# A change to a kernel

A Trainium2 kernel in raw Bass. Each change is traced through the code before it is run; then its result is given, and at the end why.

## The inputs

From the reference program:

~~~python
kernel_name = 'mk_xattn_seq_d1_seqx_r4_8824ba'
_drawn_inputs = setup_inputs
def setup_inputs(seed: int=0):
    np.random.seed(seed)
    _w = jnp.asarray
    def _rec_inputs():
        import jax
        import jax.numpy as jnp
        _rk = jax.random.key(seed)
        x = -0.000719 + 1.001 * jax.random.normal(jax.random.fold_in(_rk, 1), (8, 512, 320), jnp.float32)
        _lenS = 512 - jax.random.randint(jax.random.fold_in(_rk, 7), (8,), 0, max(1, 512 // 4) + 1, jnp.int32)
        _lenS2 = 64 - jax.random.randint(jax.random.fold_in(_rk, 8), (8,), 0, max(1, 64 // 4) + 1, jnp.int32)
        _ctx_2048P = jax.random.normal(jax.random.fold_in(_rk, 11), (8, 16, 512), jnp.float32)
        _ctx_2048c = jax.random.dirichlet(jax.random.fold_in(_rk, 511), 0.3 * jnp.ones((16,), jnp.float32), (8, 64))
        _ctx_2048t = jnp.einsum('bsk,bkd->bsd', _ctx_2048c, _ctx_2048P)
        _ctx_2048t = _ctx_2048t * jax.lax.rsqrt(jnp.mean(jnp.square(_ctx_2048t)) + 1e-12) * 0.953939
        ctx_2048 = 0.00257118 + 0.99863 * (_ctx_2048t + 0.3 * jax.random.normal(jax.random.fold_in(_rk, 611), (8, 64, 512), jnp.float32))
        fside_S_0 = jax.random.uniform(jax.random.fold_in(_rk, 12), (512,), jnp.float32, 0.0, 0.999706)
        return (x, ctx_2048, fside_S_0)
    x, ctx_2048, fside_S_0 = _rec_inputs()
    def _L0_xattn_setup():
        import jax, jax.numpy as jnp
        import numpy as np
        HEADS = 20
        NUM_TOKENS = 4
        IP_SCALE = 1.0
        SEM_SCALE = 0.5
        RESCALE = 1.0
        EPS = 1e-12
        def _l2norm(x, axis=-1):
            n = jnp.sqrt(jnp.sum(x * x, axis=axis, keepdims=True))
            return x / jnp.maximum(n, EPS)
        key = jax.random.key(seed)
        ks = jax.random.split(key, 10)
        B, S, C = (2, 256, 320)
        T, E = (81, 512)
        inp = {'hidden_states': jax.random.normal(ks[0], (B, S, C), jnp.float32), 'encoder_hidden_states': jax.random.normal(ks[1], (B, T, E), jnp.float32), 'spatial_mask': jax.random.uniform(ks[2], (S,), jnp.float32), 'W_q': jax.random.normal(ks[3], (C, C), jnp.float32) * C ** (-0.5), 'W_k': jax.random.normal(ks[4], (E, C), jnp.float32) * E ** (-0.5), 'W_v': jax.random.normal(ks[5], (E, C), jnp.float32) * E ** (-0.5), 'W_k_ip': jax.random.normal(ks[6], (E, C), jnp.float32) * E ** (-0.5), 'W_v_ip': jax.random.normal(ks[7], (E, C), jnp.float32) * E ** (-0.5), 'W_out': jax.random.normal(ks[8], (C, C), jnp.float32) * C ** (-0.5), 'b_out': jnp.zeros((C,), jnp.float32)}
        return inp
    _L0_xattn_all = _L0_xattn_setup()
    _L0_xattn_in = {k: v for k, v in _L0_xattn_all.items() if k in ('W_q', 'W_k', 'W_v', 'W_k_ip', 'W_v_ip', 'W_out', 'b_out')}
    del _L0_xattn_all
    return {'x': x, 'ctx_2048': ctx_2048, 'fside_S_0': fside_S_0, 'L0_xattn_W_q': _L0_xattn_in['W_q'], 'L0_xattn_W_k': _L0_xattn_in['W_k'], 'L0_xattn_W_v': _L0_xattn_in['W_v'], 'L0_xattn_W_k_ip': _L0_xattn_in['W_k_ip'], 'L0_xattn_W_v_ip': _L0_xattn_in['W_v_ip'], 'L0_xattn_W_out': _L0_xattn_in['W_out'], 'L0_xattn_b_out': _L0_xattn_in['b_out']}
def setup_inputs(seed=0):
    import zlib
    import numpy as np
    out = dict(_drawn_inputs(seed))
    spreads = {'L0_xattn_b_out': (0.0, 0.1)}
    factors = {}
    for name, (base, spread) in spreads.items():
        noise = np.random.default_rng([zlib.crc32(name.encode()), seed]).standard_normal(out[name].shape)
        drawn = base * np.exp(spread * noise) if base else spread * noise
        out[name] = jnp.asarray(drawn.astype(out[name].dtype))
    for name, factor in factors.items():
        out[name] = (out[name] * factor).astype(out[name].dtype)
    return out
~~~

## The kernel

This version passes the check below. Parts that the changes do not touch are left out, as marked.

~~~python
import math
from contextlib import ExitStack
import concourse.bass as bass
from concourse import mybir
F32 = mybir.dt.float32
F32R = mybir.dt.float32r
ALU = mybir.AluOpType
ACT = mybir.ActivationFunctionType
AX_X = mybir.AxisListType.X
P = 128
HEADS = 20
NIP = 4
SEM_SCALE = 0.5
EPS = 1e-12
GROUP = 4
DMA = 16
def xattn_kernel(nc, x, ctx_tokens, ip_mask, w_q, w_k, w_v, w_k_ip, w_v_ip, w_out, b_out, out):
    B, S, C = x.shape
    _, TOK, E = ctx_tokens.shape
    T = TOK - NIP
    D = C // HEADS
    SCALE = D ** -0.5
    TILES = S // P
    HALVES = TILES // 2
    HALF = 2 * P
    GROUPS = HEADS // GROUP
    UNITS = TILES * GROUPS
    GROWS = GROUP * D
    EC = E // P
    QC = -(-C // P)
    QROWS = [min(P, C - P * m) for m in range(QC)]
    PAIRS = B // 2
    NDIF = NIP - 1
    TABW = T + NDIF + D + 1
    FINW = NDIF + D + 1
    ALL_UNITS, ALL_TILES, ALL_HALVES = B * UNITS, B * TILES, B * HALVES
    XRING, YRING, SRING, ARING = 5, TILES, TILES, TILES
    ERING, TRING = 5, 4
    SLEAD, LEAD, TLEAD = 4, 3, 2
    HPC = P // D
    IPCOLS = HEADS * NDIF
    MASK_COL, ONE_COL = C + IPCOLS, C + IPCOLS + QC
    OUT_ROWS = ONE_COL + 1 - 2 * P
    KM_STEPS, GV_STEPS = GROUPS, 6
    SINGLE = ALL_TILES - TILES
    POST = [(t, 2) for t in range(0, SINGLE, 2)] + [(t, 1) for t in range(SINGLE, ALL_TILES)]
    assert TOK * 2 == P and C == 2 * P + 64 and GROWS * 2 == P and B == 8 and TILES == 4
    assert ONE_COL + 1 == QC * P
    es = ExitStack()
    with es:
        def sb(name, shape, dt=F32):
            return es.enter_context(nc.sbuf_tensor(name, shape, dt))
        def pb(name, shape):
            return es.enter_context(nc.psum_tensor(name, shape, F32))
        def sem(name):
            return es.enter_context(nc.semaphore(name))
        place_ctx = sb("place_ctx", [P, PAIRS * E])
        place_w = sb("place_w", [P, 4 * EC * C])
        place_ctxT = sb("place_ctxT", [P, 2 * EC * B * TOK])
        place_wq = sb("place_wq", [P, QC * C])
        place_used = {}
        def again(place, *shape):
            start = place_used.get(place.name, 0)
            place_used[place.name] = start + math.prod(shape)
            names = "abc"[:len(shape)]
            return place[:, start:start + math.prod(shape)].rearrange(
                f"p ({' '.join(names)}) -> p {' '.join(names)}", **dict(zip(names, shape)))
# ... lines 68 to 77 left out
        mask_sb = sb("mask_sb", [P, TILES])
# ... lines 79 to 96 left out
        u_nat = again(place_ctxT, B, C)
# ... lines 98 to 114 left out
        quad = sb("quad", [P, TILES, HEADS])
        sip = sb("sip", [P, SRING, HEADS, NDIF])
        fin = sb("fin", [P, TILES, HEADS, FINW])
        guard = again(place_ctxT, TILES, HEADS)
        quadc = again(place_ctxT, TILES, HEADS)
        rsum = again(place_ctxT, TILES, HEADS)
        lnq = again(place_ctxT, TILES, HEADS)
        rnorm = again(place_ctxT, TILES, HEADS)
        semn = again(place_wq, TILES, HEADS, NDIF)
        fused = again(place_wq, TILES, HEADS, NIP)
        ipmax = again(place_ctxT, TILES, HEADS)
        ipd = again(place_wq, TILES, HEADS, NIP)
        ipe = again(place_ctxT, TILES, HEADS, NIP)
        ipsum = again(place_ctxT, TILES, HEADS)
        iprec = again(place_ctxT, TILES, HEADS)
        ipw = sb("ipw", [P, TILES, HEADS])
        mixed = sb("mixed", [P, ARING, QC * P])
        attnT = sb("attnT", [P, QC * P], F32R)
        attnT_low = sb("attnT_low", [P, QC * P], F32R)
        y_sb = again(place_w, YRING, C)
        sc_ps = pb("sc_ps", [P, 2, 512])
        et_ps = pb("et_ps", [P, 2, 512])
        gv_ps = pb("gv_ps", [P, 2, 512])
        mi_ps = pb("mi_ps", [P, 2, 512])
        BANKS = [sc_ps[:, 0, :], sc_ps[:, 1, :], et_ps[:, 0, :], et_ps[:, 1, :], gv_ps[:, 0, :], gv_ps[:, 1, :]]
        in_ctx, in_wk, in_wq, in_wv = [sem(f"in_ctx{q}") for q in range(PAIRS)], sem("in_wk"), sem("in_wq"), sem("in_wv")
        in_wkip, in_wvip, in_wo, in_ip = sem("in_wkip"), sem("in_wvip"), sem("in_wo"), sem("in_ip")
        in_mask = sem("in_mask")
        in_x = [sem(f"in_x{n}") for n in range(XRING)]
        y_stored = [sem(f"y_stored{n}") for n in range(YRING)]
        consts_step, ident_made, consts_made, zeros_made = (
            sem("consts_step"), sem("ident_made"), sem("consts_made"), sem("zeros_made"))
        pre_ctxT, pre_k, pre_v, pre_ipn, pre_g, pre_vip, pre_u = (
# ... lines 148 to 166 left out
        scores_done, max_done, exp_done = sem("scores_done"), sem("max_done"), sem("exp_done")
        eT_done, eT_copied = sem("eT_done"), sem("eT_copied")
        gv_done, quad_done, fin_copied = sem("gv_done"), sem("quad_done"), sem("fin_copied")
        guard_made, quadc_made, rsum_made = sem("guard_made"), sem("quadc_made"), sem("rsum_made")
        lnq_made = sem("lnq_made")
        rnorm_made, semn_made, fused_made = sem("rnorm_made"), sem("semn_made"), sem("fused_made")
        attn_made, ipmax_made, ipd_made, ipe_made = (
            sem("attn_made"), sem("ipmax_made"), sem("ipd_made"), sem("ipe_made"))
        ipsum_made, iprec_made, ipw_made, pip_made = (
            sem("ipsum_made"), sem("iprec_made"), sem("ipw_made"), sem("pip_made"))
        attnT_done, attnT_hi, attnT_lo, out_done, y_made = (
            sem("attnT_done"), sem("attnT_hi"), sem("attnT_lo"), sem("out_done"), sem("y_made"))
        last_done, last_hi, last_lo = sem("last_done"), sem("last_hi"), sem("last_lo")
        LAST_ATTN, LAST_IP, LAST_OUT = BANKS[0], BANKS[1][:, 0:P], BANKS[2][:, 0:C]
        last_attnT, last_attnT_low = xh[:].rearrange("p c t -> p (c t)"), xl[:].rearrange("p c t -> p (c t)")
        out_t = out.rearrange("b (t p) c -> (b t) p c", p=P)
        def x_half(half):
            return x.rearrange("b (h t p) c -> (b h) p t c", p=P, t=2)[half]
        def q_lo_at(m, half):
            return q_lo, m + 1 if half == 0 else QC + half
        def q_copied_at(m, half):
            return q_copied, (QC - 1) * (half - 1) + m + 1
        def q_split_at(m, half):
            return q_split, (QC - 1) * (half - 1) + m + 1
        def post_at(u, after):
            for g, (t, n) in enumerate(POST):
                if GROUPS * (t + n) + after == u:
                    return g
            return None
        def ring(g):
            t, n = POST[g]
            return slice(t % TILES, t % TILES + n)
        def post_of(t):
            return t // 2 if t < SINGLE else SINGLE // 2 + t - SINGLE
        HALF_UNITS = UNITS // HALVES
        MISC = {}
        for h in range(ALL_HALVES):
            if h + 1 < ALL_HALVES:
                for n, hu in enumerate((0, 3, 5)):
                    MISC[HALF_UNITS * h + hu] = ("q", n, h + 1)
            if h + 2 < ALL_HALVES:
                for n, hu in enumerate((7, 8)):
                    MISC[HALF_UNITS * h + hu] = ("x", n, h + 2)
        for t in range(0, SINGLE, 2):
            at = HALF_UNITS * (t // 2 + 1) + 9
            MISC[at], MISC[at + 2] = ("at", 0, t), ("o", 0, t)
            at += 5 if t + 2 < SINGLE else 3
            MISC[at], MISC[at + 2] = ("at", 0, t + 1), ("o", 0, t + 1)
        for t, at in zip(range(SINGLE, ALL_TILES - 1), (5, 9, 14)):
            MISC[ALL_UNITS - HALF_UNITS + at], MISC[ALL_UNITS - HALF_UNITS + at + 2] = ("at", 0, t), ("o", 0, t)
        def misc_task(u):
            return MISC.get(u, ("", 0, 0))
        MISC_ORDER = [("x", 0, 0), ("x", 1, 0), ("q", 0, 0), ("q", 1, 0), ("q", 2, 0), ("v", 0, 0), ("x", 0, 1), ("x", 1, 1)]
        MISC_ORDER += [misc_task(u) for u in range(ALL_UNITS + UNITS) if misc_task(u)[0]]
        def misc_bank(task):
            return MISC_ORDER.index(task) % 2
        def bank_released(task):
            at = MISC_ORDER.index(task) - 2
            if at < 0:
                return None
            kind, n, index = MISC_ORDER[at]
            by_pool = kind == "q" and index > 0 and n < QC - 1
            return {"x": (xT_lo, 2 * index + n + 1), "q": q_copied_at(n, index) if by_pool else q_lo_at(n, index), "v": (v_copied, PAIRS),
                    "at": (attnT_lo, index + 1), "o": (y_made, index + 1)}[kind]
        K_BANKS, U_BANKS = (5, 4, 3), (3, 4, 5, 3, 4)
        def u_batch(u):
            b, s = divmod(u, UNITS)
            return b if s == 12 and b < B else None
        block = es.enter_context(nc.Block())
        @block.sync
        def _(sp):
            for q in range(PAIRS):
                sp.dma_start(ctx_nat[:, q, :], ctx_tokens.rearrange("(q b) t e -> q (b t) e", b=2)[q]).then_inc(in_ctx[q], DMA)
                if q == 0:
                    sp.dma_start(ip_nat[:], ctx_tokens[:, T:TOK, :]).then_inc(in_ip, DMA)
            sp.dma_start(x_nat[:, 0], x_half(0)).then_inc(in_x[0], DMA)
            sp.dma_start(wv, w_v.rearrange("(c p) n -> p c n", p=P)).then_inc(in_wv, DMA)
            sp.dma_start(wk, w_k.rearrange("(c p) n -> p c n", p=P)).then_inc(in_wk, DMA)
            sp.dma_start(wkip, w_k_ip.rearrange("(c p) n -> p c n", p=P)).then_inc(in_wkip, DMA)
            def load_square(nat, w, loaded, copies):
                sp.dma_start(nat[:, 0:QC - 1], w[0:2 * P, :].rearrange("(c p) n -> p c n", p=P)).then_inc(loaded, DMA)
                for row in copies:
                    sp.dma_start(nat[row:row + 64, QC - 1], w[2 * P:C, :]).then_inc(loaded, DMA)
            load_square(wq_nat, w_q, in_wq, (0, 64))
            sp.dma_start(wvip, w_v_ip.rearrange("(c p) n -> p c n", p=P)).then_inc(in_wvip, DMA)
            load_square(wo, w_out, in_wo, (0,))
            sp.dma_start(mask_sb[:], ip_mask.rearrange("(t p) -> p t", p=P)).then_inc(in_mask, DMA)
            for half in range(1, XRING):
                sp.dma_start(x_nat[:, half], x_half(half)).then_inc(in_x[half], DMA)
            def place_u(b):
                for m in range(2):
                    r, blk = 24 * (b % 4) + (B if b < 4 else 0), 2 * m + b // 4
                    sp.dma_start(u_nat[64 + 24 * m:88 + 24 * m, b], u_sb[r:r + 24, blk]).then_inc(u_placed[b], DMA)
                sp.dma_start(u_nat[112:124, b], u_sb[B + 12 * b:B + 12 * b + 12, 4]).then_inc(u_placed[b], DMA)
                for m in range(QC):
                    sp.dma_start(u_nat[124 + m:125 + m, b], u_sb[b:b + 1, 2 * m]).then_inc(u_placed[b], DMA)
            sp.wait_ge(u_copied, 5)
            place_u(0)
            sp.dma_start(u_nat[0:64], w_out[2 * P:C, :].unsqueeze(1).to_broadcast([64, B, C])).then_inc(u_shared, DMA)
            sp.dma_start(u_nat[127:128], b_out.rearrange("(a b c) -> a b c", a=1, b=1).to_broadcast([1, B, C])).then_inc(u_shared, DMA)
            for t in range(ALL_TILES):
                sp.wait_ge(y_made, t + 1)
                sp.dma_start(out_t[t], y_sb[:, t % YRING]).then_inc(y_stored[t % YRING], DMA)
                half = t // 2 + XRING
                if t % 2 == 1 and half < ALL_HALVES:
                    sp.dma_start(x_nat[:, half % XRING], x_half(half)).then_inc(in_x[half % XRING], DMA)
                if t % TILES == 0 and t // TILES + 1 < B:
                    place_u(t // TILES + 1)
            for s in range(YRING):
                sp.wait_ge(y_stored[s], DMA * B)
        @block.gpsimd
        def _(pool):
# ... lines 279 to 306 left out
            def km_step(b, c):
                g.tensor_tensor(
                    km[:, b % 2, c].rearrange("p s (j t) -> p s j t", t=TOK),
                    ktok[:, :, c, TOK * b:TOK * b + TOK].unsqueeze(2).to_broadcast([P, 2, GROUP, TOK]),
                    group_mask[:].unsqueeze(1).unsqueeze(3).to_broadcast([P, 2, GROUP, TOK]),
                    ALU.mult).then_inc(km_made, 1)
# ... lines 313 to 343 left out
            def builds(t, part):
                b, s = divmod(t, TILES)
                if b + 1 >= B:
                    return
                k = 2 * s + part
                if k == 0 and b == 0:
                    pool.wait_ge(v_copied, PAIRS)
                if k == 0 and b > 0:
                    pool.wait_ge(scores_done, UNITS * b)
                    pool.wait_ge(gv_done, UNITS * b)
                for c in ((0,), (1,), (2,), (3,), (4,), (), (), ())[k]:
                    km_step(b + 1, c)
                if k == 5:
                    pool.wait_ge(fused_made, t // 2)
                    pool.sem_inc(pool_turn, 1)
                if k == 6:
                    pool.wait_ge(ipd_made, t // 2)
                    pool.sem_inc(pool_turn, 1)
                if k == 7:
                    pool.wait_ge(pip_made, t // 2)
                    pool.sem_inc(pool_turn, 1)
                for n in ((), (), (), (), (), (0, 1), (2, 3), (4, 5))[k]:
                    tab_step(b + 1, n)
            def split_q(half, m):
# ... lines 368 to 377 left out
                pool.sem_inc(q_split, 1)
            def normalize(g):
                n, tiles = POST[g][1], ring(g)
                pool.wait_ge(rsum_made, g + 1)
                nc.gpsimd.tensor_tensor(
                    mixed[:, tiles, 0:C].rearrange("p t (h d) -> p t h d", d=D), fin[:, tiles, :, NDIF:NDIF + D],
                    rsum[:, tiles].unsqueeze(3).to_broadcast([P, n, HEADS, D]), ALU.mult).then_inc(attn_made, 1)
            def fuse(g):
                n, tiles = POST[g][1], ring(g)
                pool.wait_ge(rnorm_made, g + 1)
                nc.gpsimd.tensor_tensor(semn[:, tiles], fin[:, tiles, :, 0:NDIF],
                                        rnorm[:, tiles].unsqueeze(3).to_broadcast([P, n, HEADS, NDIF]), ALU.mult).then_inc(semn_made, 1)
                pool.wait_ge(semn_made, g + 1)
                nc.gpsimd.tensor_tensor(fused[:, tiles, :, 0:NDIF], semn[:, tiles], sip[:, tiles], ALU.add).then_inc(fused_made, 1)
            def centre(g):
                n, tiles = POST[g][1], ring(g)
                pool.wait_ge(ipmax_made, g + 1)
                nc.gpsimd.tensor_tensor(ipd[:, tiles], fused[:, tiles], ipmax[:, tiles].unsqueeze(3).to_broadcast([P, n, HEADS, NIP]),
                                        ALU.subtract).then_inc(ipd_made, 1)
            def weigh(g):
                (t, n), tiles = POST[g], ring(g)
                pool.wait_ge(iprec_made, g + 1)
                pool.sem_inc(pool_turn, 1)
                nc.gpsimd.tensor_tensor(ipw[:, tiles], iprec[:, tiles],
                                        mask_sb[:, t % TILES:t % TILES + n].unsqueeze(2).to_broadcast([P, n, HEADS]),
                                        ALU.mult).then_inc(ipw_made, 1)
                pool.wait_ge(ipw_made, g + 1)
                nc.gpsimd.tensor_tensor(
                    mixed[:, tiles, C:C + IPCOLS].rearrange("p t (h n) -> p t h n", n=NDIF), ipe[:, tiles, :, 0:NDIF],
                    ipw[:, tiles].unsqueeze(3).to_broadcast([P, n, HEADS, NDIF]), ALU.mult).then_inc(pip_made, 1)
            def half(h):
                before = h > 0
                builds(2 * h, 0)
                split_q(h + 1, 0)
                if before:
                    normalize(h - 1)
                    fuse(h - 1)
                builds(2 * h, 1)
                if before:
                    centre(h - 1)
                split_q(h + 1, 1)
                builds(2 * h + 1, 0)
                if before:
                    weigh(h - 1)
                builds(2 * h + 1, 1)
            for h in range(SINGLE // 2 + 1):
                half(h)
            for g in range(SINGLE // 2, len(POST)):
                normalize(g)
                if g > SINGLE // 2:
                    weigh(g - 1)
                fuse(g)
                centre(g)
            weigh(len(POST) - 1)
        @block.scalar
        def _(act):
            nc.scalar.preload_act_table_set("natural_log_exp_and_others")
            def x_hi(half, n):
                act.wait_ge(xT_done, 2 * half + n + 1)
                ps = mi_ps[:, misc_bank(("x", n, half)), :]
                if n == 0:
                    nc.scalar.copy(xh[:, 0:2, :], ps.rearrange("p (c t) -> p c t", c=2)).then_inc(xT_hi, 1)
                else:
                    nc.scalar.copy(xh[0:64, 2, :], ps[64:P, 0:HALF]).then_inc(xT_hi, 1)
            def copy_q(half, m):
                act.wait_ge(q_done, QC * half + m + 1)
                if half > 1:
                    act.wait_ge(*q_split_at(m, half - 1))
                nc.scalar.copy(q_full[:, m, :], mi_ps[:, misc_bank(("q", m, half)), 0:HALF]).then_inc(q_copied, 1)
            def q_high(half, m):
                act.wait_ge(q_done, QC * half + m + 1)
                ps = mi_ps[:, misc_bank(("q", m, half)), :]
                for a in range(QROWS[m] // 64):
                    last = nc.scalar.copy(qs[0:64, half % 2, 2 * m + a, :], ps[64 * a:64 * a + 64, 0:HALF])
                last.then_inc(q_hi, 1)
            def exps(u):
                slot, bank = u % ERING, u % 2
                act.wait_ge(max_done, u + 1)
                for j in range(GROUP):
                    last = nc.scalar.activation(e_sb[:, slot, TOK * j:TOK * j + T], sc_ps[:, bank, TOK * j:TOK * j + T],
                                                ACT.Exp, bias=negmax[:, slot, j:j + 1])
                last.then_inc(exp_done, 1)
            def copy_fin(u):
                t, c = divmod(u, GROUPS)
                act.wait_ge(quad_done, u + 1)
                ps = gv_ps[:, u % 2, 0:GROUP * TABW].rearrange("p (h w) -> p h w", w=TABW)
                nc.scalar.copy(fin[:, t % TILES, GROUP * c:GROUP * c + GROUP, :], ps[:, :, T:TABW]).then_inc(fin_copied, 1)
            def copy_eT(u):
                act.wait_ge(eT_done, u + 1)
                nc.scalar.copy(eT[:, u % TRING, :], et_ps[:, u % 2, 0:2 * P]).then_inc(eT_copied, 1)
            for q in range(PAIRS):
                if q % 2 == 0:
                    act.wait_ge(pre_ctxT, q + 1)
                    nc.scalar.copy(ctxT[:, :, P * q:P * q + P],
                                   BANKS[q].rearrange("p (c t) -> p c t", c=EC)).then_inc(ctxT_act, 1)
                else:
                    act.wait_ge(ctxT_dve, q // 2 + 1)
                nc.scalar.copy(ctxM[:, :, P * q:P * q + P].rearrange("p c (b t) -> p c b t", t=TOK)[:, :, :, 0:T],
                               BANKS[q].rearrange("p (c b t) -> p c b t", b=2, t=TOK)[:, :, :, 0:T]).then_inc(ctxM_text, 1)
# ... lines 477 to 502 left out
            exps(1)
            act.wait_ge(pre_v, PAIRS)
            nc.scalar.copy(v_sb[:, PAIRS - 1, :], mi_ps[:, 1, 0:C]).then_inc(v_copied, 1)
            x_hi(1, 0)
            x_hi(1, 1)
            copy_eT(0)
            for n in range(5):
                rows = 96 + B * (n % 2 == 0)
                act.wait_ge(pre_u, n + 1)
                nc.scalar.copy(u_sb[0:rows, n], BANKS[U_BANKS[n]][0:rows, 0:C]).then_inc(u_copied, 1)
            exps(2)
            copy_eT(1)
            def slot(u):
                norm, ip = post_at(u, 3), post_at(u, 5)
                if 0 <= u - 2 < ALL_UNITS:
                    copy_fin(u - 2)
                kind, m, index = misc_task(u - 1)
                if kind == "x":
                    x_hi(index, m)
                if kind == "q" and m < QC - 1:
                    copy_q(index, m)
                if kind == "q" and m == QC - 1:
                    q_high(index, m)
                if kind == "at":
                    act.wait_ge(attnT_done, index + 1)
                    nc.scalar.copy(attnT[:], mi_ps[:, misc_bank(("at", 0, index)), 0:QC * P]).then_inc(attnT_hi, 1)
                if norm is not None:
                    act.wait_ge(quadc_made, norm + 1)
                    nc.scalar.activation(lnq[:, ring(norm)], quadc[:, ring(norm)], ACT.Ln).then_inc(lnq_made, 1)
                if u + LEAD < ALL_UNITS:
                    exps(u + LEAD)
                if norm is not None:
                    act.wait_ge(lnq_made, norm + 1)
                    nc.scalar.activation(rnorm[:, ring(norm)], lnq[:, ring(norm)], ACT.Exp, scale=-0.5).then_inc(rnorm_made, 1)
                if u + TLEAD < ALL_UNITS:
                    copy_eT(u + TLEAD)
                if ip is not None:
                    act.wait_ge(ipd_made, ip + 1)
                    nc.scalar.activation(ipe[:, ring(ip)], ipd[:, ring(ip)], ACT.Exp).then_inc(ipe_made, 1)
                b = u_batch(u)
                if b is not None:
                    act.wait_ge(u_shared, 2 * DMA)
                    act.wait_ge(u_placed[b], 6 * DMA)
                    nc.scalar.copy(u_all[0:OUT_ROWS, b, 0], u_nat[0:OUT_ROWS, b]).then_inc(u_hi_made, 1)
            for u in range(ALL_UNITS + GROUPS + 1):
                slot(u)
            act.wait_ge(last_done, 1)
            nc.scalar.copy(last_attnT[:, 0:2 * P], LAST_ATTN[:, 0:2 * P]).then_inc(last_hi, 1)
            act.wait_ge(last_done, 2)
            nc.scalar.copy(last_attnT[:, 2 * P:3 * P], LAST_IP).then_inc(last_hi, 1)
        @block.vector
        def _(dve):
            v = nc.vector
            v.memset(tab[:], 0.0).then_inc(zeros_made, 1)
            def x_low(half, n):
                dve.wait_ge(xT_hi, 2 * half + n + 1)
                ps = mi_ps[:, misc_bank(("x", n, half)), :]
                if n == 0:
                    v.tensor_tensor(xl[:], ps.rearrange("p (c t) -> p c t", c=2), xh[:, 0:2, :].bitcast(F32),
                                    ALU.subtract).then_inc(xT_lo, 1)
                else:
                    v.tensor_tensor(xh[64:P, 2, :], ps[64:P, 0:HALF], xh[0:64, 2, :].bitcast(F32),
                                    ALU.subtract).then_inc(xT_lo, 1)
            def q_low(half, m):
                dve.wait_ge(q_hi, q_lo_at(m, half)[1])
# ... lines 568 to 573 left out
                else:
                    c = GROUPS - 1
                    v.tensor_tensor(q_rest[64:P], ps[0:64, 0:HALF], qs[0:64, half % 2, c, :].bitcast(F32),
                                    ALU.subtract).then_inc(q_rested, 1)
                    dve.wait_ge(q_rested, half + 1)
                    last = v.tensor_tensor(qs[64:P, half % 2, c, :], ps[64:P, 0:HALF], q_rest[64:P], ALU.add)
                last.then_inc(q_lo, 1)
            def maxima(u):
                t, c = divmod(u, GROUPS)
                dve.wait_ge(scores_done, u + 1)
                ps = sc_ps[:, u % 2, 0:GROUP * TOK].rearrange("p (h t) -> p h t", t=TOK)
                v.tensor_copy(sip[:, t % SRING, GROUP * c:GROUP * c + GROUP, :], ps[:, :, T:T + NDIF])
                v.tensor_reduce(negmax[:, u % ERING, :], ps[:, :, 0:T], AX_X, ALU.max, negate=True).then_inc(max_done, 1)
            def quadratic(u):
                t, c = divmod(u, GROUPS)
                dve.wait_ge(gv_done, u + 1)
                for j in range(GROUP):
                    h = GROUP * c + j
                    last = v.tensor_tensor_reduce(
                        out=junk[:, u % 2, j, 0:T], in0=gv_ps[:, u % 2, TABW * j:TABW * j + T],
                        in1=e_sb[:, u % ERING, TOK * j:TOK * j + T], scale=1.0, scalar=0.0,
                        op0=ALU.mult, op1=ALU.add, accum_out=quad[:, t % TILES, h:h + 1])
                last.then_inc(quad_done, 1)
            dve.wait_ge(in_ip, DMA)
            v.tensor_tensor_reduce(out=ip_sq[:], in0=ip_nat[:], in1=ip_nat[:], scale=1.0, scalar=0.0,
                                   op0=ALU.mult, op1=ALU.add, accum_out=ip_ss[:]).then_inc(ip_step, 1)
            dve.wait_ge(ip_step, 1)
            v.tensor_scalar(ip_ssc[:], ip_ss[:], EPS * EPS, None, ALU.max).then_inc(ip_step, 1)
# ... lines 602 to 630 left out
            v.tensor_tensor(ip_dif[:, :, :, 0:NDIF], by_batch[:, :, :, T:T + NDIF],
                            by_batch[:, :, :, TOK - 1:TOK].to_broadcast([P, EC, B, NDIF]), ALU.subtract)
            v.tensor_copy(ip_dif[:, :, :, NDIF:NIP], by_batch[:, :, :, TOK - 1:TOK]).then_inc(ip_dif_made, 1)
            dve.wait_ge(wo_hi_made, 1)
            v.tensor_tensor(wo_parts[:, 1], wo[:, 0:2], wo_parts[:, 0].bitcast(F32), ALU.subtract).then_inc(wo_lo_made, 1)
            for m in range(QC):
                for a in range(QROWS[m] // 64):
                    for half in range(2):
                        c = 2 * m + a
                        dve.wait_ge(k_hi, 2 * c + 2)
                        v.scalar_tensor_tensor(out=ktok[64 * half:64 * half + 64, 1, c, :],
                                               in0=BANKS[K_BANKS[m]][64 * a:64 * a + 64, :], scalar=SCALE,
                                               in1=ktok[64 * half:64 * half + 64, 0, c, :].bitcast(F32),
                                               op0=ALU.mult, op1=ALU.subtract).then_inc(k_lo, 1)
                if m == 1:
                    q_low(0, 0)
# ... lines 647 to 651 left out
            for m in range(QC):
# ... lines 653 to 656 left out
                v.tensor_tensor(
                    vip_bd[0:rows, m, B:B + B * hp * NDIF].rearrange("p (b h n) -> p b h n", h=hp, n=NDIF),
                    vip[:, :, 0:NDIF].unsqueeze(2).to_broadcast([rows, B, hp, NDIF]),
                    head_of_row[0:rows, 0:hp].unsqueeze(1).unsqueeze(3).to_broadcast([rows, B, hp, NDIF]),
                    ALU.mult).then_inc(vip_made, 1)
            x_low(1, 0)
            x_low(1, 1)
            maxima(2)
            def attnT_lows(t):
                dve.wait_ge(attnT_hi, t + 1)
                v.tensor_tensor(attnT_low[:], mi_ps[:, misc_bank(("at", 0, t)), 0:QC * P], attnT[:].bitcast(F32),
                                ALU.subtract).then_inc(attnT_lo, 1)
            def add_residual(product, t):
                dve.wait_ge(out_done, t + 1)
                if t >= YRING:
                    dve.wait_ge(y_stored[t % YRING], DMA * (t // YRING))
                v.tensor_tensor(y_sb[:, t % YRING], product, x_nat[:, t // 2 % XRING, t % 2], ALU.add).then_inc(y_made, 1)
            def slot(u):
                ended, top, spread, whole = (post_at(u, after) for after in (2, 4, 6, 7))
                if u + LEAD < ALL_UNITS:
                    maxima(u + LEAD)
                if spread is not None:
                    dve.wait_ge(ipe_made, spread + 1)
                    v.tensor_reduce(ipsum[:, ring(spread)], ipe[:, ring(spread)], AX_X, ALU.add).then_inc(ipsum_made, 1)
                if ended is not None:
                    t, n = POST[ended]
                    dve.wait_ge(fin_copied, GROUPS * (t + n))
                    ssum = fin[:, ring(ended), :, FINW - 1]
                    v.scalar_tensor_tensor(out=guard[:, ring(ended)], in0=ssum, scalar=EPS * EPS, in1=ssum,
                                           op0=ALU.mult, op1=ALU.mult).then_inc(guard_made, 1)
                if whole is not None:
                    dve.wait_ge(ipsum_made, whole + 1)
                    v.reciprocal(iprec[:, ring(whole)], ipsum[:, ring(whole)]).then_inc(iprec_made, 1)
                if ended is not None:
                    dve.wait_ge(guard_made, ended + 1)
                    v.tensor_tensor(quadc[:, ring(ended)], quad[:, ring(ended)], guard[:, ring(ended)], ALU.max).then_inc(quadc_made, 1)
                    v.reciprocal(rsum[:, ring(ended)], ssum).then_inc(rsum_made, 1)
                kind, m, index = misc_task(u - 2)
                if kind == "o":
                    add_residual(mi_ps[:, misc_bank(("o", 0, index)), 0:C], index)
                kind, m, index = misc_task(u - 1)
                if kind == "x" and m == 1:
                    x_low(index, m)
                if 0 <= u - 1 < ALL_UNITS:
                    quadratic(u - 1)
                if top is not None:
                    dve.wait_ge(fused_made, top + 1)
                    v.tensor_reduce(ipmax[:, ring(top)], fused[:, ring(top)], AX_X, ALU.max).then_inc(ipmax_made, 1)
                if kind == "x" and m == 0:
                    x_low(index, m)
                if kind == "q" and m == QC - 1:
                    q_low(index, m)
                b = u_batch(u - 1)
                if b is not None:
                    dve.wait_ge(u_hi_made, b + 1)
                    v.tensor_tensor(u_all[0:OUT_ROWS, b, 1], u_nat[0:OUT_ROWS, b], u_all[0:OUT_ROWS, b, 0].bitcast(F32),
                                    ALU.subtract).then_inc(u_lo_made, 1)
                if kind == "at":
                    attnT_lows(index)
            for u in range(ALL_UNITS + 2 * GROUPS - 2):
                slot(u)
            dve.wait_ge(last_hi, 1)
            v.tensor_tensor(last_attnT_low[:, 0:2 * P], LAST_ATTN[:, 0:2 * P], last_attnT[:, 0:2 * P].bitcast(F32),
                            ALU.subtract).then_inc(last_lo, 1)
            slot(ALL_UNITS + 2 * GROUPS - 2)
            dve.wait_ge(last_hi, 2)
            v.tensor_tensor(last_attnT_low[:, 2 * P:3 * P], LAST_IP, last_attnT[:, 2 * P:3 * P].bitcast(F32),
                            ALU.subtract).then_inc(last_lo, 1)
            add_residual(LAST_OUT, ALL_TILES - 1)
        @block.tensor
        def _(pe):
            mm, tr = nc.tensor.matmul, nc.tensor.transpose
            def x_transposes(half, n):
                slot = half % XRING
                if n == 0:
                    pe.wait_ge(in_x[slot], DMA * (half // XRING + 1))
                before = bank_released(("x", n, half))
                if before:
                    pe.wait_ge(*before)
                ps = mi_ps[:, misc_bank(("x", n, half)), :]
# ... lines 737 to 775 left out
            def e_transposes(u):
                pe.wait_ge(exp_done, u + 1)
                if u >= 2:
                    pe.wait_ge(eT_copied, u - 1)
                for r in range(2):
                    last = tr(et_ps[:, u % 2, P * r:P * r + P], e_sb[:, u % ERING, P * r:P * r + P], ident[:])
                last.then_inc(eT_done, 1)
            def table_products(u):
                c, b = u % GROUPS, u // UNITS
                pe.wait_ge(eT_copied, u + 1)
                if u >= 2:
                    pe.wait_ge(fin_copied, u - 1)
                if u % UNITS == 0:
                    pe.wait_ge(tab_made, GV_STEPS * (b + 1))
                for r in range(2):
                    h = GROUP * c + 2 * r
                    last = mm(gv_ps[:, u % 2, 2 * TABW * r:2 * TABW * r + 2 * TABW], eT[:, u % TRING, P * r:P * r + P],
                              tab[:, b % 2, h:h + 2, :].rearrange("p h w -> p (h w)"), start=True, stop=True)
                last.then_inc(gv_done, 1)
            def attn_transposes(t):
                pe.wait_ge(attn_made, post_of(t) + 1)
                pe.wait_ge(pip_made, post_of(t) + 1)
                before = bank_released(("at", 0, t))
                if before:
                    pe.wait_ge(*before)
                ps = mi_ps[:, misc_bank(("at", 0, t)), :]
                for c in range(QC):
                    last = tr(ps[:, P * c:P * c + P], mixed[:, t % ARING, P * c:P * c + P], ident[:])
                last.then_inc(attnT_done, 1)
            def out_steps(b, high, low):
                steps = [(high[:, P * c:P * c + P], wo_parts[:, n, c, :]) for c in range(2) for n in range(2)]
                steps += [(low[:, P * c:P * c + P], wo_parts[:, 0, c, :]) for c in range(2)]
                high2, low2 = high[0:OUT_ROWS, 2 * P:3 * P], low[0:OUT_ROWS, 2 * P:3 * P]
                steps += [(high2, u_all[0:OUT_ROWS, b, 0, :]), (high2, u_all[0:OUT_ROWS, b, 1, :]),
                          (low2, u_all[0:OUT_ROWS, b, 0, :])]
                return steps
            def out_project(t, part):
                ps = mi_ps[:, misc_bank(("o", 0, t)), 0:C]
                if part == 0:
                    pe.wait_ge(attnT_lo, t + 1)
                    before = bank_released(("o", 0, t))
                    if before:
                        pe.wait_ge(*before)
                steps = out_steps(t // TILES, attnT, attnT_low)
                for n in (range(5) if part == 0 else range(5, len(steps))):
                    last = mm(ps, steps[n][0], steps[n][1], start=n == 0, stop=n == len(steps) - 1)
                if part == 1:
                    last.then_inc(out_done, 1)
            def last_attn_transposes():
                pe.wait_ge(attn_made, len(POST))
                for c in range(2):
                    last = tr(LAST_ATTN[:, P * c:P * c + P], mixed[:, (ALL_TILES - 1) % ARING, P * c:P * c + P], ident[:])
                last.then_inc(last_done, 1)
            def last_products():
                steps = out_steps(B - 1, last_attnT, last_attnT_low)
                pe.wait_ge(last_lo, 1)
                for k in range(len(steps) - 3):
                    mm(LAST_OUT, steps[k][0], steps[k][1], start=k == 0, stop=False)
                pe.wait_ge(pip_made, len(POST))
                tr(LAST_IP, mixed[:, (ALL_TILES - 1) % ARING, 2 * P:3 * P], ident[:]).then_inc(last_done, 1)
                pe.wait_ge(last_lo, 2)
                for k in range(len(steps) - 3, len(steps)):
                    last = mm(LAST_OUT, steps[k][0], steps[k][1], start=False, stop=k == len(steps) - 1)
                last.then_inc(out_done, 1)
            pe.wait_ge(ident_made, 1)
            for q in range(PAIRS):
                pe.wait_ge(in_ctx[q], DMA)
                for c in range(EC):
                    last = tr(BANKS[q][:, P * c:P * c + P], ctx_nat[:, q, P * c:P * c + P], ident[:])
                last.then_inc(pre_ctxT, 1)
            pe.wait_ge(ipn_made, 1)
            for c in range(EC):
                last = tr(BANKS[5][:, 32 * c:32 * c + 32], ipn[:, P * c:P * c + P], ident[0:B * NIP, 0:B * NIP])
            last.then_inc(pre_ipn, 1)
            x_transposes(0, 0)
            x_transposes(0, 1)
# ... lines 852 to 859 left out
            def v_product(q, bank):
                tokens = slice(P * q, P * q + P)
                steps = [(cc[:, c, tokens], ww[:, c, :]) for cc, ww in ((ctx_hi, wv_hi), (ctx_lo, wv_hi), (ctx_hi, wv_lo))
                         for c in range(EC)]
                for n, (cc, ww) in enumerate(steps):
                    if q == 0 and n == EC:
                        pe.wait_ge(ctx_lo_made, 1)
                    if q == 0 and n == 2 * EC:
                        pe.wait_ge(wv_lo_made, 1)
                    last = mm(bank[:, 0:C], cc, ww, start=n == 0, stop=n == len(steps) - 1)
                last.then_inc(pre_v, 1)
# ... lines 871 to 912 left out
            pe.wait_ge(in_wo, 2 * DMA)
            pe.wait_ge(k_lo, 2 * GROUPS)
            for n in range(5):
                m, part = (n // 2, n % 2) if n < 4 else (2, 0)
# ... lines 917 to 920 left out
                mm(BANKS[U_BANKS[n]][0:rows, 0:C], vip_bd[0:QROWS[m], m, first:first + rows], wo[0:QROWS[m], m, :],
                   start=True, stop=True).then_inc(pre_u, 1)
                if n == 2:
                    scores(2)
# ... lines 925 to 927 left out
            def slot(u):
                if u + TLEAD < ALL_UNITS:
                    e_transposes(u + TLEAD)
                if u + SLEAD < ALL_UNITS:
                    scores(u + SLEAD)
                kind, n, index = misc_task(u - 1)
                if kind == "o":
                    if index == 0:
                        pe.wait_ge(wo_lo_made, 1)
                    if index % TILES == 0:
                        pe.wait_ge(u_lo_made, index // TILES + 1)
                    out_project(index, 1)
                kind, n, index = misc_task(u)
                early = (kind, n) == ("x", 1)
                if early and u < ALL_UNITS:
                    table_products(u)
                if kind == "x":
                    x_transposes(index, n)
                if kind == "q":
                    q_project(index, n)
                if kind == "at":
                    attn_transposes(index)
                if kind == "o":
                    if index == 0:
                        pe.wait_ge(wo_lo_made, 1)
                    out_project(index, 0)
                if not early and u < ALL_UNITS:
                    table_products(u)
            for u in range(ALL_UNITS + 2 * GROUPS - 2):
                if u == ALL_UNITS + GROUPS + 1:
                    last_attn_transposes()
                slot(u)
            last_products()
_INS = ["x", "ctx_2048", "fside_S_0", "L0_xattn_W_q", "L0_xattn_W_k", "L0_xattn_W_v",
        "L0_xattn_W_k_ip", "L0_xattn_W_v_ip", "L0_xattn_W_out", "L0_xattn_b_out"]
def kernel(**inputs):
    import numpy as _np
    import concourse.bacc as _bacc
    from concourse.bass_utils import run_bass_kernel_spmd as _run
    nc = _bacc.Bacc("TRN2", target_bir_lowering=False, num_devices=1)
    arrays, args = {}, []
    for name in _INS:
        a = _np.ascontiguousarray(inputs[name])
        arrays[f"in_{name}"] = a
        args.append(nc.dram_tensor(f"in_{name}", a.shape, mybir.dt.from_np(a.dtype), kind="ExternalInput").ap())
    out = nc.dram_tensor("out", inputs["x"].shape, F32, kind="ExternalOutput").ap()
# ... lines 974 to 978 left out
~~~

## The check

Each version is built for the chip and then run in the instruction-level simulator with its race detector on. The run must end, and the outputs must be finite and agree with the reference within bounds. A version can fail by a data race, a semaphore race, a deadlock, NaN or inf, wrong values, a read of memory that it has not written, or a refusal by the build. The simulator fills memory that was never written with NaN and refuses most reads of bytes that still belong to an earlier tile. The race detector takes semaphore waits and drains, with what follows from them, as order. Queue order serves between TensorE's matmuls and transposes, except in the row-tile case below; on another engine it does not order a compute instruction's write after an earlier compute instruction's read, whatever the distance. It also counts as data races, when nothing orders them, two engines on one PSUM bank and 32-partition quadrant, reads included; two matmuls from different row tiles of one tiling mode into one bank and quadrant; and two Pool instructions in which different Q7 cores both read or both write the same 16 partitions, the cores being counted from each operand's start partition. A wait on an engine's compute instruction covers its earlier compute instructions. Most reads of SBUF or PSUM bytes last written under another tensor's name are refused, padding included.

## Change 1, to the kernel above

~~~diff
--- before.py
+++ after.py
@@ -44,6 +44,7 @@
     KM_STEPS, GV_STEPS = GROUPS, 6
     SINGLE = ALL_TILES - TILES
     POST = [(t, 2) for t in range(0, SINGLE, 2)] + [(t, 1) for t in range(SINGLE, ALL_TILES)]
+    PLAIN = len(POST) - 2
     assert TOK * 2 == P and C == 2 * P + 64 and GROWS * 2 == P and B == 8 and TILES == 4
     assert ONE_COL + 1 == QC * P
     es = ExitStack()
@@ -132,6 +133,7 @@
         attnT = sb("attnT", [P, QC * P], F32R)
         attnT_low = sb("attnT_low", [P, QC * P], F32R)
         y_sb = again(place_w, YRING, C)
+        last_ip = again(place_w, P)
         sc_ps = pb("sc_ps", [P, 2, 512])
         et_ps = pb("et_ps", [P, 2, 512])
         gv_ps = pb("gv_ps", [P, 2, 512])
@@ -176,6 +178,7 @@
             sem("ipsum_made"), sem("iprec_made"), sem("ipw_made"), sem("pip_made"))
         attnT_done, attnT_hi, attnT_lo, out_done, y_made = (
             sem("attnT_done"), sem("attnT_hi"), sem("attnT_lo"), sem("out_done"), sem("y_made"))
+        end_step = sem("end_step")
         last_done, last_hi, last_lo = sem("last_done"), sem("last_hi"), sem("last_lo")
         LAST_ATTN, LAST_IP, LAST_OUT = BANKS[0], BANKS[1][:, 0:P], BANKS[2][:, 0:C]
         last_attnT, last_attnT_low = xh[:].rearrange("p c t -> p (c t)"), xl[:].rearrange("p c t -> p (c t)")
@@ -190,7 +193,7 @@
             return q_split, (QC - 1) * (half - 1) + m + 1
         def post_at(u, after):
             for g, (t, n) in enumerate(POST):
-                if GROUPS * (t + n) + after == u:
+                if GROUPS * (t + n) + after == u and g < PLAIN:
                     return g
             return None
         def ring(g):
@@ -212,8 +215,8 @@
             MISC[at], MISC[at + 2] = ("at", 0, t), ("o", 0, t)
             at += 5 if t + 2 < SINGLE else 3
             MISC[at], MISC[at + 2] = ("at", 0, t + 1), ("o", 0, t + 1)
-        for t, at in zip(range(SINGLE, ALL_TILES - 1), (5, 9, 14)):
-            MISC[ALL_UNITS - HALF_UNITS + at], MISC[ALL_UNITS - HALF_UNITS + at + 2] = ("at", 0, t), ("o", 0, t)
+        for t, at, after in zip(range(SINGLE, ALL_TILES - 1), (4, 7, 10), (2, 1, 1)):
+            MISC[ALL_UNITS - HALF_UNITS + at], MISC[ALL_UNITS - HALF_UNITS + at + after] = ("at", 0, t), ("o", 0, t)
         def misc_task(u):
             return MISC.get(u, ("", 0, 0))
         MISC_ORDER = [("x", 0, 0), ("x", 1, 0), ("q", 0, 0), ("q", 1, 0), ("q", 2, 0), ("v", 0, 0), ("x", 0, 1), ("x", 1, 1)]
@@ -422,13 +425,14 @@
                 builds(2 * h + 1, 1)
             for h in range(SINGLE // 2 + 1):
                 half(h)
-            for g in range(SINGLE // 2, len(POST)):
+            for g in range(SINGLE // 2, PLAIN):
                 normalize(g)
                 if g > SINGLE // 2:
                     weigh(g - 1)
                 fuse(g)
                 centre(g)
-            weigh(len(POST) - 1)
+            normalize(PLAIN)
+            normalize(PLAIN + 1)
         @block.scalar
         def _(act):
             nc.scalar.preload_act_table_set("natural_log_exp_and_others")
@@ -544,12 +548,26 @@
                     act.wait_ge(u_shared, 2 * DMA)
                     act.wait_ge(u_placed[b], 6 * DMA)
                     nc.scalar.copy(u_all[0:OUT_ROWS, b, 0], u_nat[0:OUT_ROWS, b]).then_inc(u_hi_made, 1)
-            for u in range(ALL_UNITS + GROUPS + 1):
+            def norms(g):
+                act.wait_ge(quadc_made, g + 1)
+                nc.scalar.activation(lnq[:, ring(g)], quadc[:, ring(g)], ACT.Ln).then_inc(lnq_made, 1)
+                act.wait_ge(lnq_made, g + 1)
+                nc.scalar.activation(rnorm[:, ring(g)], lnq[:, ring(g)], ACT.Exp, scale=-0.5).then_inc(rnorm_made, 1)
+            def weights(g):
+                act.wait_ge(ipd_made, g + 1)
+                nc.scalar.activation(ipe[:, ring(g)], ipd[:, ring(g)], ACT.Exp).then_inc(ipe_made, 1)
+            for u in range(ALL_UNITS + 2):
                 slot(u)
+                if u == ALL_UNITS - 2:
+                    norms(PLAIN)
+                if u == ALL_UNITS - 1:
+                    weights(PLAIN)
+            norms(PLAIN + 1)
+            weights(PLAIN + 1)
             act.wait_ge(last_done, 1)
             nc.scalar.copy(last_attnT[:, 0:2 * P], LAST_ATTN[:, 0:2 * P]).then_inc(last_hi, 1)
             act.wait_ge(last_done, 2)
-            nc.scalar.copy(last_attnT[:, 2 * P:3 * P], LAST_IP).then_inc(last_hi, 1)
+            nc.scalar.copy(last_ip[:], LAST_IP).then_inc(last_hi, 1)
         @block.vector
         def _(dve):
             v = nc.vector
@@ -673,6 +691,10 @@
                 v.tensor_tensor(y_sb[:, t % YRING], product, x_nat[:, t // 2 % XRING, t % 2], ALU.add).then_inc(y_made, 1)
             def slot(u):
                 ended, top, spread, whole = (post_at(u, after) for after in (2, 4, 6, 7))
+                if spread == PLAIN - 1:
+                    spread = None
+                if whole == PLAIN - 1:
+                    whole = None
                 if u + LEAD < ALL_UNITS:
                     maxima(u + LEAD)
                 if spread is not None:
@@ -713,15 +735,56 @@
                                     ALU.subtract).then_inc(u_lo_made, 1)
                 if kind == "at":
                     attnT_lows(index)
-            for u in range(ALL_UNITS + 2 * GROUPS - 2):
+            def clamp(g):
+                t = POST[g][0]
+                dve.wait_ge(fin_copied, GROUPS * (t + 1))
+                ssum = fin[:, ring(g), :, FINW - 1]
+                v.scalar_tensor_tensor(out=guard[:, ring(g)], in0=ssum, scalar=EPS * EPS, in1=ssum,
+                                       op0=ALU.mult, op1=ALU.mult).then_inc(guard_made, 1)
+                dve.wait_ge(guard_made, g + 1)
+                v.tensor_tensor(quadc[:, ring(g)], quad[:, ring(g)], guard[:, ring(g)], ALU.max).then_inc(quadc_made, 1)
+                v.reciprocal(rsum[:, ring(g)], ssum).then_inc(rsum_made, 1)
+            def centre(g):
+                tiles, steps = ring(g), 3 * (g - PLAIN)
+                dve.wait_ge(rnorm_made, g + 1)
+                v.tensor_tensor(semn[:, tiles], fin[:, tiles, :, 0:NDIF],
+                                rnorm[:, tiles].unsqueeze(3).to_broadcast([P, 1, HEADS, NDIF]), ALU.mult).then_inc(end_step, 1)
+                dve.wait_ge(end_step, steps + 1)
+                v.tensor_tensor(fused[:, tiles, :, 0:NDIF], semn[:, tiles], sip[:, tiles], ALU.add).then_inc(end_step, 1)
+                dve.wait_ge(end_step, steps + 2)
+                v.tensor_reduce(ipmax[:, tiles], fused[:, tiles], AX_X, ALU.max).then_inc(end_step, 1)
+                dve.wait_ge(end_step, steps + 3)
+                v.tensor_tensor(ipd[:, tiles], fused[:, tiles], ipmax[:, tiles].unsqueeze(3).to_broadcast([P, 1, HEADS, NIP]),
+                                ALU.subtract).then_inc(ipd_made, 1)
+            def weigh(g):
+                t = POST[g][0]
+                dve.wait_ge(ipe_made, g + 1)
+                v.tensor_reduce(ipsum[:, ring(g)], ipe[:, ring(g)], AX_X, ALU.add).then_inc(ipsum_made, 1)
+                dve.wait_ge(ipsum_made, g + 1)
+                v.reciprocal(iprec[:, ring(g)], ipsum[:, ring(g)]).then_inc(iprec_made, 1)
+                dve.wait_ge(iprec_made, g + 1)
+                v.scalar_tensor_tensor(
+                    out=mixed[:, t % ARING, C:C + IPCOLS].rearrange("p (h n) -> p h n", n=NDIF), in0=ipe[:, t % TILES, :, 0:NDIF],
+                    scalar=mask_sb[:, t % TILES:t % TILES + 1], in1=iprec[:, t % TILES].unsqueeze(2).to_broadcast([P, HEADS, NDIF]),
+                    op0=ALU.mult, op1=ALU.mult).then_inc(pip_made, 1)
+            for u in range(ALL_UNITS + 1):
                 slot(u)
+                if u == ALL_UNITS - 4:
+                    weigh(PLAIN - 1)
+                if u == ALL_UNITS - 3:
+                    clamp(PLAIN)
+                if u == ALL_UNITS - 2:
+                    centre(PLAIN)
+                if u == ALL_UNITS - 1:
+                    weigh(PLAIN)
+            clamp(PLAIN + 1)
+            attnT_lows(ALL_TILES - 2)
+            centre(PLAIN + 1)
+            weigh(PLAIN + 1)
             dve.wait_ge(last_hi, 1)
             v.tensor_tensor(last_attnT_low[:, 0:2 * P], LAST_ATTN[:, 0:2 * P], last_attnT[:, 0:2 * P].bitcast(F32),
                             ALU.subtract).then_inc(last_lo, 1)
-            slot(ALL_UNITS + 2 * GROUPS - 2)
-            dve.wait_ge(last_hi, 2)
-            v.tensor_tensor(last_attnT_low[:, 2 * P:3 * P], LAST_IP, last_attnT[:, 2 * P:3 * P].bitcast(F32),
-                            ALU.subtract).then_inc(last_lo, 1)
+            add_residual(mi_ps[:, misc_bank(("o", 0, ALL_TILES - 2)), 0:C], ALL_TILES - 2)
             add_residual(LAST_OUT, ALL_TILES - 1)
         @block.tensor
         def _(pe):
@@ -828,15 +891,16 @@
                 last.then_inc(last_done, 1)
             def last_products():
                 steps = out_steps(B - 1, last_attnT, last_attnT_low)
-                pe.wait_ge(last_lo, 1)
-                for k in range(len(steps) - 3):
+                pe.wait_ge(last_hi, 1)
+                for k in range(4):
                     mm(LAST_OUT, steps[k][0], steps[k][1], start=k == 0, stop=False)
                 pe.wait_ge(pip_made, len(POST))
                 tr(LAST_IP, mixed[:, (ALL_TILES - 1) % ARING, 2 * P:3 * P], ident[:]).then_inc(last_done, 1)
-                pe.wait_ge(last_lo, 2)
-                for k in range(len(steps) - 3, len(steps)):
-                    last = mm(LAST_OUT, steps[k][0], steps[k][1], start=False, stop=k == len(steps) - 1)
-                last.then_inc(out_done, 1)
+                pe.wait_ge(last_lo, 1)
+                for k in range(4, 6):
+                    mm(LAST_OUT, steps[k][0], steps[k][1], start=False, stop=False)
+                pe.wait_ge(last_hi, 2)
+                mm(LAST_OUT, last_ip[0:OUT_ROWS], u_nat[0:OUT_ROWS, B - 1], start=False, stop=True).then_inc(out_done, 1)
             pe.wait_ge(ident_made, 1)
             for q in range(PAIRS):
                 pe.wait_ge(in_ctx[q], DMA)
@@ -938,7 +1002,7 @@
                         pe.wait_ge(u_lo_made, index // TILES + 1)
                     out_project(index, 1)
                 kind, n, index = misc_task(u)
-                early = (kind, n) == ("x", 1)
+                early = (kind, n) == ("x", 1) or u == ALL_UNITS - 1
                 if early and u < ALL_UNITS:
                     table_products(u)
                 if kind == "x":
@@ -953,10 +1017,10 @@
                     out_project(index, 0)
                 if not early and u < ALL_UNITS:
                     table_products(u)
-            for u in range(ALL_UNITS + 2 * GROUPS - 2):
-                if u == ALL_UNITS + GROUPS + 1:
-                    last_attn_transposes()
+            for u in range(ALL_UNITS + 2):
                 slot(u)
+            last_attn_transposes()
+            slot(ALL_UNITS + 2)
             last_products()
 _INS = ["x", "ctx_2048", "fside_S_0", "L0_xattn_W_q", "L0_xattn_W_k", "L0_xattn_W_v",
         "L0_xattn_W_k_ip", "L0_xattn_W_v_ip", "L0_xattn_W_out", "L0_xattn_b_out"]
~~~

### Trace

1. The diff, in order.
 - `PLAIN = len(POST) - 2` is added.
 - `last_ip` takes P columns of `place_w`, and semaphore `end_step` is new.
 - `post_at` returns None for g >= PLAIN.
 - The MISC places of tiles 28 to 30 move to offsets (4, 7, 10), with "o" following by (2, 1, 1).
 - Pool stops after PLAIN posts and then runs two `normalize` calls.
 - Act gets `norms` and `weights`, ends at ALL_UNITS + 2, and copies LAST_IP to `last_ip`.
 - Dve drops spread/whole for PLAIN-1, gets `clamp`, `centre` and `weigh`, runs ALL_UNITS + 1 slots, and calls `attnT_lows(30)` and `add_residual(30)` explicitly.
 - PE reorders `last_products` (using `last_ip` and `u_nat`), makes u = ALL_UNITS-1 early, and shortens its loop.

2. Constants. S=512 gives TILES=4. HEADS=20 and GROUP=4 give GROUPS=5 and UNITS=20. HALVES=2, so HALF_UNITS=10. B=8 gives ALL_UNITS=160, ALL_TILES=32 and SINGLE=28. POST has 14 pairs and 4 singles, 18 entries. PLAIN=16, so POST[14..17] are tiles 28, 29, 30 and 31.

3. `post_at`. g=14 matches u = 145+after and g=15 matches 150+after. Tiles 30 and 31 now come only from the explicit calls. On dve, g=15 has ended=152 and top=154. Its spread (156) and whole (157) are dropped and replaced by `weigh(15)` after slot 156. Act's `ip` for g=15 is at slot 155, so `ipe_made` reaches 16 before that wait. The counts agree.

4. Pool loop: g=14 runs normalize, fuse, centre; g=15 runs normalize, weigh(14), fuse, centre. `weigh(14)` needs `iprec_made` 15 from dve slot 152 (whole, 145+7), and `normalize(15)` needs `rsum_made` 16 from the same slot. `pip_made` therefore reaches 15 from Pool, and dve's `weigh(15)` makes it 16. In the printed lines `pool_turn` is only incremented.

5. MISC by hand. The pair loop ends with t=26: `at = 10*(13+1)+9` = 149. It places ("at",26) at 149 and ("o",26) at 151. Since 28 < 28 is false, `at += 3` gives 152: ("at",27) at 152 and ("o",27) at 154. The old single loop began at 150+5 = 155, clear of that. The new one begins at 150+4 = 154. Is key 154 written twice? Yes: `MISC[ALL_UNITS - HALF_UNITS + at]` with at=4 is MISC[154] = ("at",0,28), which replaces ("o",0,27). No later line restores it. The remaining entries are o28 at 156, at29 at 157, o29 at 158, at30 at 160 and o30 at 161.

6. Could something else issue tile 27's projection? PE calls `out_project` only from `misc_task`, and dve calls `add_residual` only from `misc_task(u - 2)`, apart from explicit calls for tiles 30 and 31. Tile 27 is issued by neither. MISC_ORDER, built from the same dict, ends: at26, o26, at27, at28, o28, at29, o29, at30, o30. `index` never searches for o27, so the build raises no lookup error for it.

7. Semaphores up to the loss. Projections 0..26 take `out_done` to 27, and `add_residual` 0..26 takes `y_made` to 27, the last in dve slot 153. PE slot 154: `attn_transposes(28)` needs `attn_made` 15 and `pip_made` 15, both reached (step 4). Its bank release is the task two before, o26, so `y_made` >= 27, which is met. Act slot 155 copies attnT, and dve slot 155 runs `attnT_lows(28)`, making `attnT_lo` 29.

8. PE slot 156: `out_project(28, 0)` needs `attnT_lo` 29 (met) and, for its bank, at27's `attnT_lo` >= 28 (met). PE slot 157 has `e_transposes(159)`, then `out_project(28, 1)`. Its wait `u_lo_made >= 8` belongs to batch 7, whose `u_batch` slot is 152, long past. `out_done` becomes 28, not 29. Then `attn_transposes(29)` needs `pip_made` 16, from dve after slot 156. Slot 156 on dve needs only `gv_done` 156, from PE slot 155. Met. Its bank release is at28's `attnT_lo` 29, also met.

9. Dve slot 157 does `quadratic(156)`, then `clamp(16)` waits `fin_copied` >= 155. Act slot 156 copies fin 154, giving 155. Dve slot 158 then has `misc_task(156)` = o28: `add_residual(..., 28)` waits `out_done >= 29`. The count stands at 28. The next increment can only be `out_project(29, 1)` in PE slot 159.

10. PE slot 158 has ("o",0,29), with `out_project(29, 0)` in front of that. It waits `attnT_lo >= 30`. Dve's `attnT_lows(29)` sits at the end of dve slot 158 (`misc_task(157)` = at29), behind the blocked `add_residual(28)`. It also waits for the release of o28, `y_made >= 29`, while `y_made` is 27. PE waits for dve and dve waits for `out_done`, which only PE raises. Could Act break it? Act raises neither `out_done`, `attnT_lo` nor `y_made`. SP stands at `wait_ge(y_made, 28)` as well. The cycle is closed.

11. Could an earlier race come first? The first new dve accesses are in `weigh(15)`. It writes mixed slot 1, columns C to C+IPCOLS. The previous reader is PE's `attn_transposes(25)`, followed by `attnT_hi` and dve's wait in `attnT_lows(25)`, which orders it. `ipsum` and `iprec` slot 1 were last read by Pool's `weigh(12)`; Pool's later `fused_made` 16 was awaited by dve at top, and the wait covers Pool's earlier work. `mask_sb` is now read by dve. Pool's wait on `in_mask` is in left-out lines if anywhere, though DMA data that Pool has consumed would be ordered through `ipd_made` and `ipe_made`.

12. `clamp(16)` writes guard, quadc and rsum slot 2. The previous quadc reader, Act's Ln for g=13, precedes `ipe_made` 14, which dve awaited. The rsum reader, Pool's `normalize(13)`, precedes `fused_made` 14, also awaited. No unordered pair appears there. The banks around the missing task are also guarded: at28 shares o26's bank after `y_made` 27, and o28 shares at27's bank after `attnT_lo` 28, which followed Act's copy.

13. Operands: `weigh` uses a [P,1] SBUF scalar and SBUF tensors on the Vector engine, as the Trainium skill's scalar-operand section of VectorE permits. The closing matmul takes `last_ip` and `u_nat`, both F32 views. Room in `place_w` behind `y_sb` cannot be formed, since earlier `again` calls are left out. These end accesses come after the block in step 10.

14. Weighing. The key collision at 154 removes tile 27's projection on every schedule, and the counters then fall one short. The forecast is a hang with dve at `out_done >= 29` and PE at `attnT_lo >= 30`. The missing output of tile 27 would be a second fault, never reached.

Verdict before the run: it deadlocks (chance of passing: 3 in 100).

### Result

The version deadlocked.

~~~text
DeadlockException: Deadlock detected!
simulate(): machine quiescent with 16 timeline(s) still parked — deadlock:
  Core 0: DVE waits for PE, PE waits for DVE.
  Core 0: DVE is stuck at I-4677 (E
~~~

## Trying a fix

Step 5 found the fault: the new offset 4 writes `MISC[154]`, where tile 27's "o" stood. The message, cut after "I-4677 (E", says only that DVE and PE wait for each other; that fits step 10's pair, `out_done` >= 29 and `attnT_lo` >= 30.

~~~diff
--- before.py
+++ after.py
@@ -216,5 +216,5 @@
             at += 5 if t + 2 < SINGLE else 3
             MISC[at], MISC[at + 2] = ("at", 0, t + 1), ("o", 0, t + 1)
-        for t, at, after in zip(range(SINGLE, ALL_TILES - 1), (4, 7, 10), (2, 1, 1)):
+        for t, at, after in zip(range(SINGLE, ALL_TILES - 1), (5, 7, 10), (1, 1, 1)):
             MISC[ALL_UNITS - HALF_UNITS + at], MISC[ALL_UNITS - HALF_UNITS + at + after] = ("at", 0, t), ("o", 0, t)
         def misc_task(u):
~~~

Tile 28's transposes move to 155 and its projection stays at 156, so key 154 keeps tile 27. `out_done` then reaches 28 in PE slot 155 and 29 in slot 157, before dve slots 156 and 158 need them. Transposes and projection of tile 28 are now adjacent, as for tiles 29 and 30; each copy to `attnT` still follows the previous projection. The unrun ending, with `last_ip` in `place_w` and the mixed final accumulation, remains the risk. Chance of passing: 84 in 100.

The patched version passed the check.

The run confirms that the ending left unrun by the deadlock, `last_ip` and the final accumulation included, passes too; the patched version was not run on a chip. The patch cures the fault: key 154 keeps tile 27, and the waits are untouched. It gives up starting tile 28's transposes at slot 154; they begin at 155, still with the projection at 156. No other printed place shows the same slip.

## Why change 1 failed

A dict keeps one value per key, and the waits count tiles: both rules come from the code. Before the change the single tiles began at key 155, past the pair loop's last key, and nothing else kept the two loops apart. The Trainium skill's hang guide lists unsatisfiable semaphore waits as a cause of hangs, so a chip would hang too (not run).

The trace in hindsight. The trace's forecast was right, by the right cause. Step 5 decided it; steps 7, 9 and 10 carried it to the cycle, and their counts hold.

Step 11 is false in "`ipsum` and `iprec` slot 1 were last read by Pool's `weigh(12)`": Pool reads only `iprec`; `ipsum` is read by DVE's `v.reciprocal`. Step 8 is false in "Slot 156 on dve needs only `gv_done` 156": `maxima(159)` there also waits for `scores_done` 160, which PE slot 155 supplies, so the conclusion stands.

The first result fits no earlier race or refusal being met. Room in `place_w` (step 13) and the `mask_sb` order (step 11) rested on left-out lines; the patched version passes the check with both in place. Step 14's missing output of tile 27 has the same origin as the hang, so no second mend was needed.

To carry over. When a change moves entries of a schedule held in a dict, list the keys of every loop that fills it around the seam and look for a repeat; then compare each counted wait with the increments that remain.
